# First router phase: PSUM banks of the logits per tile group, and the order of the rank read and the running expert count

A Trainium2 kernel in raw Bass, reviewed for correctness before it was run.

## The reference

~~~python
import numpy as np
import jax
import jax.numpy as jnp
def _softmax(x, axis=-1):
    return jax.nn.softmax(x, axis=axis)
def _gelu(x):
    return jax.nn.gelu(x, approximate=True)
def _silu(x):
    return jax.nn.silu(x)
def _sigmoid(x):
    return jax.nn.sigmoid(x)
def _layernorm(x, axis=-1, eps=1e-05):
    m = jnp.mean(x, axis=axis, keepdims=True)
    v = jnp.var(x, axis=axis, keepdims=True)
    return (x - m) / jnp.sqrt(v + eps)
def _scatter_add(tgt, idx, src, axis=0):
    return tgt.at[idx].add(src)
def _segment_sum(src, seg, n):
    return jax.ops.segment_sum(src, seg, n)
kernel_name = 'mk_macaron_d1_jaxref_r8_71a774'
def setup_inputs(seed: int=0):
    np.random.seed(seed)
    _w = jnp.asarray
    def _L0_attn_setup():
        import jax, jax.numpy as jnp
        import numpy as np
        from jax import lax
        BLOCKS = 16
        NUM_HEADS = 8
        KEY_DIM = 64
        WIDTH = 64
        D_MODEL = 256
        def _forward(x, conv_w, conv_b, wq, bq, wk, bk, wv, bv, wo, bo, proj_w, proj_b):
            N, T, D = x.shape
            xp = jnp.pad(x, ((0, 0), (2, 0), (0, 0)))
            qkv = lax.conv_general_dilated(xp, conv_w, window_strides=(1,), padding='VALID', dimension_numbers=('NWC', 'WIO', 'NWC')) + conv_b
            q, k, v = jnp.split(qkv, 3, axis=-1)
            block_len = T // BLOCKS
            qb = q.reshape(N * BLOCKS, block_len, WIDTH)
            kb = k.reshape(N * BLOCKS, block_len, WIDTH)
            vb = v.reshape(N * BLOCKS, block_len, WIDTH)
            qh = jnp.einsum('bsd,dhk->bshk', qb, wq) + bq
            kh = jnp.einsum('bsd,dhk->bshk', kb, wk) + bk
            vh = jnp.einsum('bsd,dhk->bshk', vb, wv) + bv
            scale = 1.0 / jnp.sqrt(jnp.asarray(KEY_DIM, qh.dtype))
            scores = jnp.einsum('bqhk,bshk->bhqs', qh * scale, kh)
            causal = jnp.tril(jnp.ones((block_len, block_len), bool))
            scores = jnp.where(causal[None, None], scores, jnp.asarray(-1000000000.0, scores.dtype))
            attn = jax.nn.softmax(scores, axis=-1)
            ctx = jnp.einsum('bhqs,bshk->bqhk', attn, vh)
            mha_out = jnp.einsum('bqhk,hko->bqo', ctx, wo) + bo
            mha_out = mha_out.reshape(N, T, WIDTH)
            out = mha_out @ proj_w + proj_b
            return out
        key = jax.random.key(seed)
        ks = jax.random.split(key, 8)
        N, T = (4, 512)
        s = lambda *sh: 0.02
        x = jax.random.normal(ks[0], (N, T, D_MODEL), jnp.float32)
        conv_w = jax.random.normal(ks[1], (3, D_MODEL, 3 * WIDTH), jnp.float32) * 0.02
        conv_b = jnp.zeros((3 * WIDTH,), jnp.float32)
        wq = jax.random.normal(ks[2], (WIDTH, NUM_HEADS, KEY_DIM), jnp.float32) * 0.05
        wk = jax.random.normal(ks[3], (WIDTH, NUM_HEADS, KEY_DIM), jnp.float32) * 0.05
        wv = jax.random.normal(ks[4], (WIDTH, NUM_HEADS, KEY_DIM), jnp.float32) * 0.05
        bq = jnp.zeros((NUM_HEADS, KEY_DIM), jnp.float32)
        bk = jnp.zeros((NUM_HEADS, KEY_DIM), jnp.float32)
        bv = jnp.zeros((NUM_HEADS, KEY_DIM), jnp.float32)
        wo = jax.random.normal(ks[5], (NUM_HEADS, KEY_DIM, WIDTH), jnp.float32) * 0.05
        bo = jnp.zeros((WIDTH,), jnp.float32)
        proj_w = jax.random.normal(ks[6], (WIDTH, D_MODEL), jnp.float32) * 0.05
        proj_b = jnp.zeros((D_MODEL,), jnp.float32)
        return dict(x=x, conv_w=conv_w, conv_b=conv_b, wq=wq, bq=bq, wk=wk, bk=bk, wv=wv, bv=bv, wo=wo, bo=bo, proj_w=proj_w, proj_b=proj_b)
    _L0_attn_in = _L0_attn_setup()
    def _L0_ffn_setup():
        import jax, jax.numpy as jnp
        import numpy as np
        from jax import lax
        TOP_K = 2
        NORM_TOPK = True
        W_SCALE = 0.02
        key = jax.random.key(seed)
        k1, k2, k3, k4 = jax.random.split(key, 4)
        B, S, D = (4, 256, 256)
        E, H = (8, 176)
        x = jax.random.normal(k1, (B, S, D), dtype=jnp.float32)
        gate_up_proj = jax.random.normal(k2, (E, 2 * H, D), dtype=jnp.float32) * W_SCALE
        down_proj = jax.random.normal(k3, (E, D, H), dtype=jnp.float32) * W_SCALE
        router_w = jax.random.normal(k4, (E, D), dtype=jnp.float32) * W_SCALE
        return {'x': x, 'gate_up_proj': gate_up_proj, 'down_proj': down_proj, 'router_w': router_w}
    _L0_ffn_in = _L0_ffn_setup()
    _d = {'L0_attn_x': _L0_attn_in['x'], 'L0_attn_conv_w': _L0_attn_in['conv_w'], 'L0_attn_conv_b': _L0_attn_in['conv_b'], 'L0_attn_wq': _L0_attn_in['wq'], 'L0_attn_bq': _L0_attn_in['bq'], 'L0_attn_wk': _L0_attn_in['wk'], 'L0_attn_bk': _L0_attn_in['bk'], 'L0_attn_wv': _L0_attn_in['wv'], 'L0_attn_bv': _L0_attn_in['bv'], 'L0_attn_wo': _L0_attn_in['wo'], 'L0_attn_bo': _L0_attn_in['bo'], 'L0_attn_proj_w': _L0_attn_in['proj_w'], 'L0_attn_proj_b': _L0_attn_in['proj_b'], 'L0_ffn_gate_up_proj': _L0_ffn_in['gate_up_proj'], 'L0_ffn_down_proj': _L0_ffn_in['down_proj'], 'L0_ffn_router_w': _L0_ffn_in['router_w']}
    _x0 = _d['L0_attn_x']
    _d['L0_attn_x'] = jax.random.normal(jax.random.fold_in(jax.random.key(seed), 1), (2, 2048, 256), dtype=_x0.dtype)
    del _x0
    return _d
def reference(L0_attn_x, L0_attn_conv_w, L0_attn_conv_b, L0_attn_wq, L0_attn_bq, L0_attn_wk, L0_attn_bk, L0_attn_wv, L0_attn_bv, L0_attn_wo, L0_attn_bo, L0_attn_proj_w, L0_attn_proj_b, L0_ffn_gate_up_proj, L0_ffn_down_proj, L0_ffn_router_w):
    def _L0_attn_ref(x, conv_w, conv_b, wq, bq, wk, bk, wv, bv, wo, bo, proj_w, proj_b):
        import jax, jax.numpy as jnp
        import numpy as np
        from jax import lax
        BLOCKS = 16
        NUM_HEADS = 8
        KEY_DIM = 64
        WIDTH = 64
        D_MODEL = 256
        def _forward(x, conv_w, conv_b, wq, bq, wk, bk, wv, bv, wo, bo, proj_w, proj_b):
            N, T, D = x.shape
            xp = jnp.pad(x, ((0, 0), (2, 0), (0, 0)))
            qkv = lax.conv_general_dilated(xp, conv_w, window_strides=(1,), padding='VALID', dimension_numbers=('NWC', 'WIO', 'NWC')) + conv_b
            q, k, v = jnp.split(qkv, 3, axis=-1)
            block_len = T // BLOCKS
            qb = q.reshape(N * BLOCKS, block_len, WIDTH)
            kb = k.reshape(N * BLOCKS, block_len, WIDTH)
            vb = v.reshape(N * BLOCKS, block_len, WIDTH)
            qh = jnp.einsum('bsd,dhk->bshk', qb, wq) + bq
            kh = jnp.einsum('bsd,dhk->bshk', kb, wk) + bk
            vh = jnp.einsum('bsd,dhk->bshk', vb, wv) + bv
            scale = 1.0 / jnp.sqrt(jnp.asarray(KEY_DIM, qh.dtype))
            scores = jnp.einsum('bqhk,bshk->bhqs', qh * scale, kh)
            causal = jnp.tril(jnp.ones((block_len, block_len), bool))
            scores = jnp.where(causal[None, None], scores, jnp.asarray(-1000000000.0, scores.dtype))
            attn = jax.nn.softmax(scores, axis=-1)
            ctx = jnp.einsum('bhqs,bshk->bqhk', attn, vh)
            mha_out = jnp.einsum('bqhk,hko->bqo', ctx, wo) + bo
            mha_out = mha_out.reshape(N, T, WIDTH)
            out = mha_out @ proj_w + proj_b
            return out
        return _forward(x, conv_w, conv_b, wq, bq, wk, bk, wv, bv, wo, bo, proj_w, proj_b)
    def _L0_ffn_ref(x, gate_up_proj, down_proj, router_w):
        import jax, jax.numpy as jnp
        import numpy as np
        from jax import lax
        TOP_K = 2
        NORM_TOPK = True
        W_SCALE = 0.02
        B, S, D = x.shape
        E = gate_up_proj.shape[0]
        h = x.reshape(-1, D)
        T = h.shape[0]
        logits = h @ router_w.T
        probs = jax.nn.softmax(logits.astype(jnp.float32), axis=-1)
        vals, idx = lax.top_k(probs, TOP_K)
        if NORM_TOPK:
            vals = vals / vals.sum(axis=-1, keepdims=True)
        combine = jnp.zeros((T, E), dtype=probs.dtype)
        combine = combine.at[jnp.arange(T)[:, None], idx].add(vals)
        def step(acc, per_expert):
            gup, dp, cw = per_expert
            gate, up = jnp.split(h @ gup.T, 2, axis=-1)
            y = jax.nn.silu(gate) * up @ dp.T
            return (acc + cw[:, None].astype(acc.dtype) * y, None)
        out, _ = lax.scan(step, jnp.zeros_like(h), (gate_up_proj, down_proj, combine.T))
        return out.reshape(B, S, D)
    x = L0_attn_x
    x = x + 0.5 * _L0_ffn_ref(_layernorm(x, axis=-1), L0_ffn_gate_up_proj, L0_ffn_down_proj, L0_ffn_router_w)
    x = x + _L0_attn_ref(_layernorm(x, axis=-1), L0_attn_conv_w, L0_attn_conv_b, L0_attn_wq, L0_attn_bq, L0_attn_wk, L0_attn_bk, L0_attn_wv, L0_attn_bv, L0_attn_wo, L0_attn_bo, L0_attn_proj_w, L0_attn_proj_b)
    x = x + 0.5 * _L0_ffn_ref(_layernorm(x, axis=-1), L0_ffn_gate_up_proj, L0_ffn_down_proj, L0_ffn_router_w)
    return x
_drawn_inputs = setup_inputs
def setup_inputs(seed=0):
    import zlib
    import numpy as np
    out = dict(_drawn_inputs(seed))
    spreads = {'L0_attn_conv_b': (0.0, 0.434),
     'L0_attn_bq': (0.0, 0.8),
     'L0_attn_bk': (0.0, 0.8),
     'L0_attn_bv': (0.0, 0.1),
     'L0_attn_bo': (0.0, 0.1),
     'L0_attn_proj_b': (0.0, 0.1)}
    factors = {'L0_attn_conv_w': 2.765,
     'L0_attn_wq': 8.0,
     'L0_attn_wk': 8.0,
     'L0_ffn_gate_up_proj': 5.4,
     'L0_ffn_down_proj': 5.086,
     'L0_ffn_router_w': 5.97}
    for name, (base, spread) in spreads.items():
        noise = np.random.default_rng([zlib.crc32(name.encode()), seed]).standard_normal(out[name].shape)
        drawn = base * np.exp(spread * noise) if base else spread * noise
        out[name] = jnp.asarray(drawn.astype(out[name].dtype))
    for name, factor in factors.items():
        out[name] = (out[name] * factor).astype(out[name].dtype)
    return out
~~~

## The kernel before

This version failed with a data race:

~~~text
PsumBankConflict: PSUM bank conflict (core 0): DVE READ(F) and the earlier PE WRITE(F) both use PSUM bank 4, partitions 0-31, and nothing orders them: the earlier instruction is PE instruction #38 and engine DVE is only synchronized with PE instructions through #34. Two engines may not access one 2048-byte PSUM bank within the same 32-partition quadrant at the same time, reads included and whether or not their bytes overlap (here partitions 0-127 on PE and 0-127 on DVE): the bank is one single-ported RAM per partition and the hardware does not arbitrate. On trn2 the NEFF runs to completion and NRT reports TRAINIUM_NC_ERROR_TYPE_PSUM_COLLISION (NRT_EXEC_COMPLETED_WITH_ERR, code 1004), a colliding read can return corrupted data and a colliding Activation or DVE write is mostly dropped; measured for every pairing of a PE write, an Activation read or write and a DVE read or write in one block, clean across quadrants and across banks. Order the two with a semaphore wait, or put them on different banks. (neuron-cc's scheduler fences such pairs, in a pass concourse does not run; Tile serializes the accesses to each PSUM bank.)
Prior Instruction I-6957 :  PE Matmult out=[dt.float32@F_set+64:[[512, 128], [1, 8]]] in=[dt.float32@rw_sb_set+8:[[16, 128], [1, 8]], dt.float32@hT_sb_set+128:[[512, 128], [1, 128]]] start_tensor_calc=False stop_tensor_calc=True tile_size=(128, 128) tile_position=(0, 0) 
[cut]
~~~

Parts that the change does not touch are left out, as marked.

~~~python
from contextlib import ExitStack
import numpy as np
import concourse.bass as bass
from concourse import mybir
ALU = mybir.AluOpType
ACT = mybir.ActivationFunctionType
AX = mybir.AxisListType
F32 = mybir.dt.float32
F32R = mybir.dt.float32r
BF16 = mybir.dt.bfloat16
F16 = mybir.dt.float16
I32 = mybir.dt.int32
P = 128
BATCH, SEQ, D = 2, 2048, 256
TOKENS = BATCH * SEQ
TILES = TOKENS // P
DC = D // P
E, TOPK = 8, 2
H = 176
GU = 2 * H
HA, HB = 128, H - 128
HBP, HT = 64, 96
HB2 = HBP + HB
A_AT, B_AT = DC * GU, DC * GU + D
EW = DC * GU + 2 * D
SLOT_TILES = (TOPK * TOKENS + E * (P - 1)) // P
SLOT_TILES += SLOT_TILES % 2
HROW = D + 2
REGION = TOKENS + P
SPARE_TILES = SLOT_TILES - TOPK * TOKENS // P
TAPS, W = 3, 64
NH, KD = 8, 64
SCALE = float(KD) ** -0.5
LG_AT = 3 * P
V_AT = TAPS * 2 * W
GATHER, COMBINE, POST = 8, 5, 5
HEAD_AT = [4 * (h % 2) + h // 2 for h in range(NH)]
GROUP = 8
GROUPS = TILES // GROUP
STATS = ((0, 4), (4, 4), (8, 8), (16, 8), (24, 8))
SEED_AFTER = {2: 2, 8: 3, 14: 4}
LEAD = 4
RANKS_AFTER = {20: 0, 25: 1, 30: 2}
HALF_WAY = TOKENS // 2
CHUNK = 4
CHUNKS = TILES // CHUNK
WEIGHTS_AFTER = {16: 0, 19: 1, 22: 2, 25: 3, 28: 4}
POOL_LOW = 4
EPS = 1e-5
MAGIC = 12582912.0
MASKED = -1e9
# ... lines 52 to 57 left out
class Steps:
    def __init__(self, eng, sem, gate=None):
        self.eng, self.sem, self.gate, self.n = eng, sem, gate, 0
    def did(self, instruction):
        instruction.then_inc(self.sem, 1)
        self.n += 1
# ... lines 64 to 67 left out
def macaron_kernel(nc, x, conv_w, conv_b, wq, wk, wvT, wo, bq, bk, bo, proj_w, proj_b, gupT, dpT, rwT,
                   out, h_dram, y_dram):
    ctx = ExitStack()
    with ctx:
        def sb(name, shape, dt=F32):
            return ctx.enter_context(nc.sbuf_tensor(name, shape, dt))
        def pb(name, banks):
            return ctx.enter_context(nc.psum_tensor(name, [P, 512 * banks], F32))
        def sem(name):
            return ctx.enter_context(nc.semaphore(name))
# ... lines 78 to 82 left out
        h_regions = nc.dram_tensor("h_regions", (E * REGION + SPARE_TILES * P, HROW), F32, kind="Internal").ap()
# ... lines 84 to 122 left out
        shared = sb("shared", [P, 3584])
        hT_sb = sb("hT_sb", [P, 2, D])
        lg = sb("lg", [P, TILES, E])
        pick1 = sb("pick1", [P, TILES, TOPK])
        oh = sb("oh", [P, TILES, TOPK, E])
        oh8 = sb("oh8", [P, GROUP, TOPK, E])
        sel_bf = sb("sel_bf", [P, TILES, E], BF16)
        wts = sb("wts", [P, TOPK, TILES])
        wtmp = sb("wtmp", [P, 2, TILES])
# ... lines 132 to 153 left out
        sel4 = sb("sel4", [P, 4, E], BF16)
        so_far = sb("so_far", [P, E], BF16)
        group_sum = sb("group_sum", [P, E])
        rank4 = sb("rank4", [P, 4, TOPK, E])
        place4 = sb("place4", [P, 4, TOPK])
# ... lines 159 to 172 left out
        RING = 4
        PAIRS = 4
# ... lines 175 to 187 left out
        def lane_num(j):
            return lane_halves[j // TILES][:, j % TILES, :]
        in_attention = Overlay(shared)
        qkh = in_attention.take(P, NH, P)
# ... lines 192 to 200 left out
        prec = sb("prec", [P, 2, NH])
        mhaT = sb("mhaT", [P, P])
        eps = sb("eps", [P, 1])
        astats = sb("astats", [P, 2, 6])
        moments = sb("moments", [P, 2, 2, 2])
        lnvar = sb("lnvar", [P, 2])
        arstd = sb("arstd", [P, 2])
        at = sb("at", [P, 2])
        shift = sb("shift", [P, 2])
        A = pb("A", 1)
        B = pb("B", 1)
        CC = pb("CC", 2)
        F = pb("F", 1)
        SS = pb("SS", 2)
        G = pb("G", 1)
        loaded = sem("loaded")
        made = sem("made")
        const = sem("const")
        phase = sem("phase")
        dve = sem("dve")
        pool_steps = sem("pool_steps")
        room = sem("room")
        w_in = [sem(f"w_in{k}") for k in range(2)]
        wprep = sem("wprep")
        projb = sem("projb")
        qk_scaled = sem("qk_scaled")
        a_chain = sem("a_chain")
        passed_pe = sem("passed_pe")
        high = sem("high")
        low = sem("low")
        first = {n: sem(f"first_{n}") for n in ("stats seed rstd normed transposed copied stored0 stored1 logits "
                                             "picked ranked counted lanes tiles table tokens").split()}
        x_in = [sem(f"x_in{g}") for g in range(CHUNKS)]
        R = [dict() for _ in range(2)]
        for L in range(2):
            for n in ("diff", "expd", "gate_pool", "weights_at", "g0", "g1", "g2", "g3", "rowsT", "rowsT_hi", "rowsT_lo", "gu", "silu",
                      "hid", "hidT", "hidT_hi", "hidT_lo",
                      "y", "y_sb", "st0", "st1", "st2", "st3", "dest"):
                if n not in (("dest",), ("weights_at",))[L]:
                    R[L][n] = sem(f"r{L}_{n}")
        T = {n: sem(f"a_{n}") for n in (
            "g0", "g1", "g2", "g3", "gate", "combined", "before", "after", "seed", "rstd", "normed", "xT",
            "xT_sb", "halo", "conv", "qk", "vhi", "qkv", "qkh", "qkh_sb", "vo", "vo_sb", "scores", "max", "exp", "rec",
            "norm", "prT", "prT_even", "prT_odd", "mha", "mhaT", "out", "res", "routed", "hrT", "hT", "logits", "lg",
            "picked", "ranked", "ranks_read", "dest", "counted", "pads_at", "row_table", "weights_table", "pads", "dummies",
            *(f"sent{q}" for q in range(GROUP)))}
        y_first = [sem(f"y_in{g}") for g in range(TILES // 2 - CHUNKS - RING)]
        written = sem("written")
        rw_in = sem("rw_in")
        final = sem("final")
        final_act = sem("final_act")
        scaled = sem("scaled")
        summed = sem("summed")
        passed_dve = sem("passed_dve")
        passed_pool = sem("passed_pool")
        ENGINES = 5
        block = ctx.enter_context(nc.Block())
        x_rows = x.rearrange("b s d -> (b s) d").rearrange("(i p) d -> p i d", p=P)
        out_rows = out.rearrange("b s d -> (b s) d").rearrange("(i p) d -> p i d", p=P)
        x_view = x_sb[:, :].rearrange("p (i d) -> p i d", d=D)
        w_view = w_lo[:, :].rearrange("p (e n) -> p e n", n=EW)
        halves = (slice(0, E // 2), slice(E // 2, E))
        w_loads = [[(w_view[:, of, 0:DC * GU], gupT[:, of, :]), (w_view[0:HA, of, A_AT:A_AT + D], dpT[0:HA, of, :]),
                    (w_view[0:HB, of, B_AT:B_AT + D], dpT[HA:H, of, :]),
                    (w_view[HBP:HB2, of, B_AT:B_AT + D], dpT[HA:H, of, :])] for of in halves]
        loads = [(conv_sb[:, :, :], conv_w), (convb_sb[:, 0:1], conv_b[0:2 * W, :]),
                  (cbv_sb[0:W, :], conv_b[2 * W:3 * W, :]), (wqk_sb[0:W, :], wq), (wqk_sb[W:2 * W, :], wk),
                 (bqk_sb[:, 0, :], bq.rearrange("a (m p) -> p (a m)", p=P)),
                 (bqk_sb[:, 1, :], bk.rearrange("a (m p) -> p (a m)", p=P)), (wvT_sb[:, :, :], wvT),
                 (wo_sb[:, :, :], wo), (bo_sb[:, :], bo), (proj_sb[0:W, :], proj_w), (proj_sb[W:2 * W, :], proj_w),
                 (projb_sb[0:1, :], proj_b), (projb_sb[32:33, :], proj_b)]
        N_CONST = 12 + BATCH + 6
        def weight_parts(e):
            for rows_of, at, width in ((P, 0, B_AT), (HB2, B_AT, D)):
                cols = bass.ds(e * EW + at, width)
                yield w_lo[0:rows_of, cols], w_hi[0:rows_of, cols], w_lo[0:rows_of, cols].bitcast(F32R)
        y_tokens = y_dram[0:TOPK * TOKENS, :].rearrange("(i p k) d -> p i (k d)", p=P, k=TOPK)
        def y_pairs(g):
            held, n = (w_lo[:, :], g) if g < 9 else (w_hi[:, :].bitcast(F32), g - 9)
            return held[:, n * 4 * D:(n + 1) * 4 * D].rearrange("p (i d) -> p i d", d=TOPK * D)
        def y_in(g):
            if g < len(y_first):
                return y_first[g], 16
            g -= len(y_first)
            return (x_in[g], 32) if g < CHUNKS else (R[1][f"g{g - CHUNKS}"], 16 * (SLOT_TILES // RING + 1))
        def x_tile(t):
            return x_sb[:, bass.ds(t * D, D)]
        def after(eng, sem, n):
            if not isinstance(n, int) or n > 0:
                eng.wait_ge(sem, n)
        FIRST_TURN, LAST_TURN = -GATHER, TILES + POST
        FIRST_RSTD = 1 - COMBINE
        PICKS = {9: (0, 4), 13: (4, 4), 17: (8, 4), 21: (12, 4), 25: (16, 4), 29: (20, 4), 31: (24, 2), 32: (26, 2),
                 35: (28, 2), 36: (30, 2)}
        MID, LATE = 32, 36
        SENDS = {**{b + 10: (b,) for b in range(16)}, 26: (16, 17), 27: (18, 19), 30: (20,), 31: (21, 22, 23),
                 32: (24, 25), 33: (26, 27), 35: (28, 29), 36: (30, 31)}
        def placed(i, at_end):
            now, before = PICKS.get(i), PICKS.get(i - 1)
            if at_end:
                return now if now and now[1] < 4 else None
            return before if before and before[1] == 4 else None
        def turns(turn):
            for i in range(FIRST_TURN, LAST_TURN):
                turn(i)
        BY_ACT = [t for t in range(TILES) if t % 8 in (2, 4, 7)]
        LOADED = 8
        ROUNDS = (SLOT_TILES - RING - 4) // RING
# ... lines 309 to 316 left out
        def is_tile(s):
            return not isinstance(s, int) or 0 <= s < SLOT_TILES
        def there(b):
            return 0 <= b < TILES
        def upto(n):
            return min(n, TILES)
        @block.sync
        def _(sp):
# ... lines 325 to 521 left out
        def _(a):
# ... lines 523 to 556 left out
            def attention():
                t = T
                def turn(i):
# ... lines 560 to 571 left out
                    if there(i - POST):
                        b = i - POST
                        a.wait_ge(t["hrT"], b + 1)
                        after(a, t["logits"], b)
                        a.activation(hT_sb[:, 0, :], A[:, D:2 * D], ACT.Copy).then_inc(t["hT"], 1)
                    if there(i + 2):
                        a.wait_ge(t["qk"], i + 3)
# ... lines 579 to 614 left out
            def attention_weights():
                a.activation(wqk_sb[0:W, :], wqk_sb[0:W, :], ACT.Copy, scale=SCALE).then_inc(qk_scaled, 1)
                a.activation(bqk_sb[:, 0, :], bqk_sb[:, 0, :], ACT.Copy, scale=SCALE).then_inc(qk_scaled, 1)
                a.wait_ge(wprep, 2)
                a.activation(wvo_hi[:, :], SS[:, 0:512], ACT.Copy).then_inc(wprep, 1)
                a.activation(wvo_sum[:, :], G[0:W + 1, 0:W], ACT.Copy).then_inc(wprep, 1)
            def first_norm():
                a.preload_act_table_set("natural_log_exp_and_others")
                def seed(c):
                    at, n = STATS[c]
                    a.wait_ge(first["stats"], c + 1)
                    a_steps.did(a.activation(lnv[:, at:at + n], mv[:, at:at + n, 1], ACT.Ln, bias=eps[:, 0:1]))
                    a_steps.wait()
                    a.activation(rstd[:, at:at + n], lnv[:, at:at + n], ACT.Exp, scale=-0.5).then_inc(first["seed"], 1)
# ... lines 629 to 646 left out
                for t in range(TILES):
                    a.wait_ge(first["transposed"], t + 1)
                    a.activation(hT_sb[:, t % 2, :], (A, B)[t % 2][:, 0:D], ACT.Copy).then_inc(first["copied"], 1)
                    if t in SEED_AFTER:
                        seed(SEED_AFTER[t])
# ... lines 652 to 683 left out
        def _(v):
# ... lines 685 to 696 left out
            def first_stats(c):
                at, n = STATS[c]
                for b in range(at, at + n):
                    if b % CHUNK == 0:
                        v.wait_ge(x_in[b // CHUNK], 16)
                    st.did(v.bn_stats(stats[:, b, :], x_tile(b)))
                st.wait()
                v.sem_inc(passed_dve, 1)
                for b in range(at, at + n):
                    ins = v.bn_aggr(mv[:, b, :], stats[:, b, :])
                ins.then_inc(first["stats"], 1)
            def add_experts(z, t, q, rows_in):
                v.wait_ge(z[f"g{q}"], rows_in)
                for k in range(TOPK):
                    st.did(v.scalar_tensor_tensor(out=x_tile(t), in0=yg[:, q, k, :], scalar=wts[:, k, t:t + 1],
                                                  in1=x_tile(t), op0=ALU.mult, op1=ALU.add))
                    st.wait()
                v.sem_inc(z["combined"], 1)
            def last_sum():
                by_dve = [t for t in range(TILES) if t not in BY_ACT]
                for pair in zip(by_dve[0::2], by_dve[1::2]):
                    done = []
                    for k in range(TOPK):
                        for n, t in enumerate(pair):
# ... lines 721 to 723 left out
                                v.wait_ge(dve, done[n])
                            ins = v.scalar_tensor_tensor(out=x_tile(t),
                                                         in0=y_pairs(t // 2)[:, t % 2, k * D:(k + 1) * D],
                                                         scalar=wts[:, k, t:t + 1], in1=x_tile(t),
                                                         op0=ALU.mult, op1=ALU.add)
                            if k == 0:
                                st.did(ins)
                                done.append(st.n)
                            else:
                                ins.then_inc(final, 1)
            def step(i):
                st.did(i)
                st.wait()
            def first_pick(g):
                of = slice(g * GROUP, (g + 1) * GROUP)
                wide = [P, GROUP, TOPK, E]
                ranks = erank[:, :].unsqueeze(1).unsqueeze(1).to_broadcast(wide)
                v.wait_ge(first["logits"], g + 1)
                step(v.tensor_copy(lg[:, of, :], F[:, of.start * E:of.stop * E].rearrange("p (i e) -> p i e", e=E)))
                for b in range(of.start, of.stop):
                    ins = v.max(best[:, b, :], lg[:, b, :])
                step(ins)
                step(v.tensor_tensor(oh[:, of, :, :], lg[:, of, :].unsqueeze(2).to_broadcast(wide),
                                     best[:, of, 0:TOPK].unsqueeze(3).to_broadcast(wide), ALU.is_equal))
                step(v.tensor_tensor(oh[:, of, :, :], oh[:, of, :, :], ranks, ALU.mult))
                step(v.tensor_reduce(pick1[:, of, 0], oh[:, of, 0, :], AX.X, ALU.min))
                step(v.tensor_tensor(oh8[:, :, 0, :], pick1[:, of, 0:1].to_broadcast([P, GROUP, E]),
                                     ranks[:, :, 0, :], ALU.is_equal))
                step(v.scalar_tensor_tensor(out=oh[:, of, 1, :], in0=oh8[:, :, 0, :], scalar=float(E),
                                            in1=oh[:, of, 1, :], op0=ALU.mult, op1=ALU.add))
                step(v.tensor_reduce(pick1[:, of, 1], oh[:, of, 1, :], AX.X, ALU.min))
                step(v.tensor_tensor(oh[:, of, :, :], pick1[:, of, :].unsqueeze(3).to_broadcast(wide), ranks,
                                     ALU.is_equal))
                st.did(v.tensor_tensor(sel_bf[:, of, :], oh[:, of, 0, :], oh[:, of, 1, :], ALU.add))
                st.wait()
                v.sem_inc(first["picked"], 1)
            def count_picks(g):
                of = slice(g * GROUP, (g + 1) * GROUP)
                v.wait_ge(first["ranked"], g + 1)
                step(v.tensor_reduce(group_sum[:, :], sel_bf[:, of, :].rearrange("p i e -> p e i"), AX.X, ALU.add))
                v.tensor_tensor(so_far[:, :], so_far[:, :], group_sum[:, :], ALU.add).then_inc(first["counted"], 1)
            def first_places(g):
                of = slice(g * GROUP, (g + 1) * GROUP)
                wide = [P, GROUP, TOPK, E]
                step(v.tensor_tensor(oh8[:, :, :, :], oh[:, of, :, :],
                                     CC[:, 512 + of.start * E:512 + of.stop * E].rearrange("p (i e) -> p i e", e=E)
                                     .unsqueeze(2).to_broadcast(wide), ALU.mult))
                step(v.tensor_reduce(rank1[:, of, :], oh8[:, :, :, :], AX.X, ALU.add))
                step(v.tensor_scalar(rank_tile[:, of, :], rank1[:, of, :], 0.5 - P / 2, 1.0 / P, ALU.add, ALU.mult))
                step(v.tensor_scalar(rank_tile[:, of, :], rank_tile[:, of, :], MAGIC, MAGIC, ALU.add, ALU.subtract))
                step(v.scalar_tensor_tensor(out=slane[:, of, :], in0=rank_tile[:, of, :], scalar=-float(P),
                                            in1=rank1[:, of, :], op0=ALU.mult, op1=ALU.add))
            def first_lanes(g, first_b, last_b):
                for b in range(g * GROUP + first_b, g * GROUP + last_b):
                    for k in range(TOPK):
                        ins = v.tensor_scalar(lane_num(TOPK * b + k), iota_f[:, :], slane[:, b, k:k + 1],
                                              number_off[:, b:b + 1], ALU.is_equal, ALU.mult)
                if last_b == GROUP:
                    ins.then_inc(first["lanes"], 1)
            def first_tiles(g):
                n = GROUP * TOPK
                v.tensor_tensor(tile_oh[:, g * n:(g + 1) * n, :],
                                iota_f[:, 0:SLOT_TILES].unsqueeze(1).to_broadcast([P, n, SLOT_TILES]),
                                stile[:, g * GROUP:(g + 1) * GROUP, :].rearrange("p i k -> p (i k)").unsqueeze(2)
                                .to_broadcast([P, n, SLOT_TILES]), ALU.is_equal).then_inc(first["tiles"], 1)
            def first_starts():
                v.wait_ge(first["ranked"], GROUPS + 1)
                step(v.tensor_copy(ecnt[:, :], CC[:, 512 + TILES * E:512 + (TILES + 1) * E]))
                step(v.tensor_scalar(etil[:, :], ecnt[:, :], P / 2 - 0.5, 1.0 / P, ALU.add, ALU.mult))
                step(v.tensor_scalar(etil[:, :], etil[:, :], MAGIC, MAGIC, ALU.add, ALU.subtract))
                step(v.tensor_tensor_scan(etcum[:, :], etil[:, :], zeros[:, 0:E], 0.0, ALU.add, ALU.add))
                step(v.tensor_tensor(start_tile[:, :], etcum[:, :], etil[:, :], ALU.subtract))
                step(v.tensor_tensor(starts, oh[:, :, :, :], start_tile[:, :].unsqueeze(1).unsqueeze(1)
                                     .to_broadcast([P, TILES, TOPK, E]), ALU.mult))
                step(v.tensor_reduce(stile[:, :, :], starts, AX.X, ALU.add))
                step(v.tensor_tensor(stile[:, :, :], stile[:, :, :], rank_tile[:, :, :], ALU.add))
            def low_part(e):
                for n, (whole, hi, lo) in enumerate(weight_parts(e)):
                    v.wait_ge(high, 2 * e + n + 1)
                    v.tensor_tensor(lo, whole, hi.bitcast(F32), ALU.subtract).then_inc(low, 1)
            def first_layer():
                r = R[0]
                for c in range(len(STATS)):
                    first_stats(c)
                first_pick(0)
                first_pick(1)
                count_picks(0)
                first_places(0)
                v.sem_inc(room, 1)
                first_lanes(0, 0, GROUP)
                first_pick(2)
                count_picks(1)
                first_places(1)
                v.sem_inc(room, 1)
                first_lanes(1, 0, GROUP)
                count_picks(2)
                first_places(2)
                low_part(POOL_LOW)
                v.sem_inc(room, 1)
                first_lanes(2, 0, GROUP // 2)
                first_pick(3)
                v.tensor_tensor(wtmp[:, 1, :], best[:, :, 1], best[:, :, 0], ALU.subtract).then_inc(r["diff"], 1)
                first_lanes(2, GROUP // 2, GROUP)
                count_picks(3)
                first_places(3)
                first_starts()
                for g in range(GROUPS - 1):
                    first_tiles(g)
                v.sem_inc(room, 1)
                first_lanes(3, 0, GROUP)
                first_tiles(3)
                step(v.tensor_tensor(eidw, etcum[0:1, :].unsqueeze(1).to_broadcast([1, SLOT_TILES, E]),
                                     iota_f[0:1, 0:SLOT_TILES].unsqueeze(2).to_broadcast([1, SLOT_TILES, E]),
                                     ALU.is_le))
                v.wait_ge(first["table"], 1)
                v.tensor_scalar(tok_i[:, :], CC[:, 0:SLOT_TILES], float(HALF_WAY), None, ALU.add
                                ).then_inc(first["tokens"], 1)
                step(v.tensor_reduce(eidf[:, :], eidw[:, :, 0:E - 1], AX.X, ALU.add))
                v.tensor_scalar(at_i[:, 0:SLOT_TILES], eidf[:, :], float(EW), None, ALU.mult
                                ).then_inc(r["weights_at"], 1)
                for e in range(POOL_LOW + 1, E):
                    low_part(e)
                v.wait_ge(wprep, 5)
                v.tensor_tensor(wvo_lo[:, :], SS[:, 0:512], wvo_hi[:, :].bitcast(F32), ALU.subtract).then_inc(wprep, 1)
                v.tensor_tensor(mha_bias[0:W, :], G[0:W, W:W + 1], bo_sb[:, :], ALU.add).then_inc(wprep, 1)
                v.scalar_tensor_tensor(out=slot_i[:, :, :], in0=stile[:, :, :], scalar=float(P), in1=slane[:, :, :],
# ... lines 850 to 857 left out
            def finish_route(L):
                r, t = R[L], T
                v.tensor_tensor(wtmp[:, 1, :], best[:, :, 1], best[:, :, 0], ALU.subtract).then_inc(r["diff"], 1)
                v.wait_ge(t["counted"], 1)
                step(v.tensor_copy(ecnt[:, :], G[:, D:D + E]))
                v.scalar_tensor_tensor(out=pad_i[:, :], in0=iota_f[0:1, 0:E], scalar=float(REGION), in1=ecnt[0:1, :],
# ... lines 864 to 870 left out
                step(v.tensor_tensor(skipped, passed[0:1, :, :],
                                     skip_rows[0:1, :].unsqueeze(1).to_broadcast([1, SLOT_TILES, E]), ALU.mult))
                step(v.tensor_reduce(eidf[:, :], skipped, AX.X, ALU.add))
                v.scalar_tensor_tensor(out=row_i[:, :], in0=iota_f[0:1, 0:SLOT_TILES], scalar=float(P),
                                       in1=eidf[:, :], op0=ALU.mult, op1=ALU.add).then_inc(t["row_table"], 1)
                step(v.tensor_reduce(expert_of[:, :], passed[:, :, 0:E - 1], AX.X, ALU.add))
                v.tensor_scalar(at_i[:, :], expert_of[0:1, :], float(EW), None, ALU.mult).then_inc(t["weights_table"], 1)
                finish_weights(r)
            def experts(r, send):
                v.sem_inc(r["hid"], 2)
                v.sem_inc(r["rowsT_lo"], 2)
                v.sem_inc(r["hidT_lo"], 2)
                st.did(v.memset(hid[:, :, H:], 0.0))
                st.wait()
                def hid_s(p, s):
# ... lines 886 to 917 left out
            def attention():
                t = T
                def pick(first, n):
                    at_4, slots = first % 4, slice(first % GROUP, first % GROUP + n)
                    of = slice(at_4, at_4 + n)
                    ranks = erank[:, :].unsqueeze(1).unsqueeze(1).to_broadcast([P, n, TOPK, E])
                    def step(i):
                        st.did(i)
                        st.wait()
                    v.wait_ge(t["lg"], first + n)
                    v.sem_inc(passed_dve, 1)
                    for j in range(at_4, at_4 + n):
                        ins = v.max(best[:, first - at_4 + j, :], lg4[:, j, :])
# ... lines 931 to 935 left out
                    v.tensor_tensor(hr[:, slots, D], y_row[:, first:first + n], zeros[:, 0:n], ALU.add)
                    step(v.tensor_reduce(pick4[:, of, 0], oh4[:, of, 0, :], AX.X, ALU.min))
                    step(v.tensor_tensor(rank4[:, of, 0, :], pick4[:, of, 0:1].to_broadcast([P, n, E]),
                                         ranks[:, :, 0, :], ALU.is_equal))
                    step(v.scalar_tensor_tensor(out=oh4[:, of, 1, :], in0=rank4[:, of, 0, :], scalar=float(E),
                                                in1=oh4[:, of, 1, :], op0=ALU.mult, op1=ALU.add))
                    v.tensor_tensor(hr[:, slots, D + 1], pick4[:, of, 0], iota_f[:, E:E + 1].to_broadcast([P, n]),
                                    ALU.add)
                    step(v.tensor_reduce(pick4[:, of, 1], oh4[:, of, 1, :], AX.X, ALU.min))
                    step(v.tensor_tensor(oh4[:, of, :, :], pick4[:, of, :].unsqueeze(3).to_broadcast([P, n, TOPK, E]),
                                         ranks, ALU.is_equal))
# ... lines 947 to 951 left out
                def read_ranks(first, n):
                    of = slice(first % 4, first % 4 + n)
                    v.wait_ge(t["ranked"], first + n)
                    v.tensor_tensor(rank4[:, of, :, :], oh4[:, of, :, :],
                                    G[:, D:D + n * E].rearrange("p (i e) -> p i e", e=E).unsqueeze(2)
# ... lines 957 to 972 left out
                def copy_logits(b):
                    v.wait_ge(t["logits"], b + 1)
                    v.tensor_tensor(lg4[:, b % 4, :], B[:, LG_AT:LG_AT + E], zeros[:, 0:E], ALU.add
                                    ).then_inc(t["lg"], 1)
                def turn(i):
                    u = i % GROUP
# ... lines 979 to 999 left out
                    if there(i):
                        v.wait_ge(t["scores"], i + 1)
                        v.tensor_reduce(nmax[:, u % 2, :], SS[:, :].rearrange("p (h s) -> p h s", s=P), AX.X, ALU.max,
                                        negate=True).then_inc(t["max"], 1)
                    if i in PICKS and i not in (MID, LATE):
# ... lines 1005 to 1007 left out
                    if there(i - 2):
                        b = i - 2
                        v.wait_ge(t["out"], b + 1)
                        st.did(v.tensor_tensor(x_tile(b), x_tile(b), G[:, 0:D], ALU.add))
                        st.wait()
                        v.sem_inc(t["res"], 1)
                        st.did(v.bn_stats(astats[:, 1, :], x_tile(b)))
                        st.wait()
                        v.sem_inc(passed_dve, 1)
                        v.bn_aggr(moments[:, u % 2, 1, :], astats[:, 1, :]).then_inc(t["after"], 1)
                    if i == MID:
# ... lines 1019 to 1033 left out
                    if there(i + COMBINE):
                        b, q = i + COMBINE, (u + COMBINE) % PAIRS
                        add_experts(t, b, q, 16 * TOPK // PAIRS * (b - q + PAIRS))
                        st.did(v.bn_stats(astats[:, 0, :], x_tile(b)))
                        st.wait()
                        v.sem_inc(passed_dve, 1)
                        v.bn_aggr(moments[:, u % 2, 0, :], astats[:, 0, :]).then_inc(t["before"], 1)
                    if there(i):
# ... lines 1042 to 1060 left out
                v.tensor_copy(ones_r[:, :], ones_bf[:, :]).then_inc(projb, 1)
                st.did(v.tensor_copy(projb_parts[:, :], zeros[:, 0:D]))
                st.wait()
                v.tensor_copy(projb_parts[0:1, :], projb_sb[0:1, :]).then_inc(projb, 1)
                st.did(v.tensor_copy(projb_parts[32:33, :], projb_sb[32:33, :]))
                st.wait()
                v.tensor_tensor(projb_parts[32:33, :], projb_sb[32:33, :], projb_parts[32:33, :].bitcast(F32),
                                ALU.subtract).then_inc(projb, 1)
                v.memset(so_far[:, :], 0.0)
                st.did(v.memset(moments[:, :, :, :], 1.0))
                v.memset(xT[:, 0, :, 0:TAPS - 1], 0.0).then_inc(const, 1)
                turns(turn)
            v.memset(so_far[:, :], 0.0)
            first_layer()
            experts(R[0], False)
# ... lines 1076 to 1080 left out
        def _(pe):
            at_regs = [[pe.alloc_register(f"weights_at{k}_{u}") for u in range(LOADED)] for k in range(2)]
            def weights_vo():
                for h in range(NH):
                    for half in range(2):
                        i = pe.matmul(SS[W * half:W * (half + 1), h * W:(h + 1) * W], wvT_sb[:, h, 0:W], wo_sb[:, h, :],
                                      start=True, stop=True)
                i.then_inc(wprep, 1)
# ... lines 1089 to 1099 left out
                        pe.wait_ge(final_act, n - 1)
                    pe.matmul(acc, ident[:, :], x_tile(t), start=True, stop=False)
                    for k in range(TOPK):
                        i = pe.matmul(acc, ident[:, :], y_pairs(t // 2)[:, t % 2, k * D:(k + 1) * D],
                                      start=False, stop=(k == TOPK - 1))
                    i.then_inc(summed, 1)
            def first_router():
                z = first
                def turn(t):
                    pe.wait_ge(z["normed"], t + 1)
                    pe.wait_ge(z["copied"], t + 1)
                    for c in range(DC):
                        i = pe.transpose((A, B)[t % 2][:, c * P:(c + 1) * P],
                                         h_rings[t // GROUP % 2][:, t % GROUP, c * P:(c + 1) * P], ident[:, :])
                    i.then_inc(z["transposed"], 1)
                def logits(t):
                    pe.wait_ge(z["copied"], t + 3)
                    for c in range(DC):
                        i = pe.matmul(F[:, t * E:(t + 1) * E], hT_sb[:, t % 2, c * P:(c + 1) * P],
                                      rw_sb[:, c * E:(c + 1) * E], start=(c == 0), stop=(c == DC - 1))
                    if t % GROUP == GROUP - 1:
                        i.then_inc(z["logits"], 1)
                turn(0)
                for t in range(1, TILES):
                    turn(t)
                    logits(t - 1)
                    if t in RANKS_AFTER:
                        first_ranks(RANKS_AFTER[t])
                logits(TILES - 1)
            def first_ranks(g):
                out = CC[:, 512 + g * GROUP * E:512 + (g + 1) * GROUP * E]
                pe.wait_ge(first["picked"], g + 1)
                after(pe, first["counted"], g)
                pe.matmul(out, before_bf[:, :], sel_bf[:, g * GROUP:(g + 1) * GROUP, :], start=True, stop=False,
                          skip_group_check=True)
                for j in range(GROUP - 1):
                    i = pe.matmul(out[:, (j + 1) * E:], ones_bf[:, :],
                                  sel_bf[:, g * GROUP + j, :].unsqueeze(1).to_broadcast([P, GROUP - 1 - j, E]),
                                  start=False, stop=False, skip_group_check=True)
                i = pe.matmul(out, ones_bf[:, :], so_far[:, :].unsqueeze(1).to_broadcast([P, GROUP, E]),
                              start=False, stop=True, skip_group_check=True)
                i.then_inc(first["ranked"], 1)
            def first_counts():
                pe.wait_ge(first["counted"], GROUPS)
                pe.matmul(CC[:, 512 + TILES * E:512 + (TILES + 1) * E], ones_bf[:, :], so_far[:, :], start=True,
                          stop=True, skip_group_check=True).then_inc(first["ranked"], 1)
            def first_table():
                n = GROUP * TOPK
# ... lines 1148 to 1154 left out
            def experts(r):
# ... lines 1156 to 1159 left out
                def load_at(first):
                    regs = at_regs[first // LOADED % 2]
                    pe.load(regs, at_i[0:1, first:first + LOADED])
                    return [pe.snap(reg, min_val=0, max_val=(E - 1) * EW) for reg in regs]
                def turn_rows(s):
                    pe.wait_ge(r[f"g{s % RING}"], 16 * (s // RING + 1))
# ... lines 1166 to 1187 left out
                def down(s, e):
                    u = s
                    pe.wait_ge(r["y_sb"], s + 1)
                    pe.wait_ge(r["hidT_lo"], s + 1 + 2)
                    acc = SS[:, 512 * (u % 2):512 * (u % 2) + D]
                    at_a, at_b = bass.ds(e + A_AT, D), bass.ds(e + B_AT, D)
                    pe.matmul(acc, hidA_hi[:, u % 2, :], w_hi[:, at_a], start=True, stop=False)
# ... lines 1195 to 1211 left out
            def attention():
                t = T
                def turn(i):
                    u = i % GROUP
                    if there(i + 2):
# ... lines 1217 to 1219 left out
                        after(pe, t["qkv"], b)
                        after(pe, t["lg"], i - POST)
                        pe.sem_inc(passed_pe, 1)
                        for k in range(TAPS):
# ... lines 1224 to 1310 left out
                    if i in PICKS:
# ... lines 1312 to 1323 left out
                        pe.matmul(G[:, D:D + n * E], ones_bf[:, :],
                                  so_far[:, :].unsqueeze(1).to_broadcast([P, n, E]), start=False, stop=True,
                                  skip_group_check=True).then_inc(t["ranked"], n)
                turns(turn)
                pe.wait_ge(t["dest"], TILES)
                pe.matmul(G[:, D:D + E], ones_bf[:, :], so_far[:, :], start=True, stop=True).then_inc(t["counted"], 1)
            pe.wait_ge(rw_in, 16)
            pe.wait_ge(const, 4)
# ... lines 1332 to 1351 left out
def kernel(**inputs):
# ... lines 1353 to 1377 left out
    for name, v in f32.items():
        v = _np.ascontiguousarray(v)
        arrays[f"in_{name}_dram"] = v
        args.append(nc.dram_tensor(f"in_{name}_dram", v.shape, _mybir.dt.from_np(v.dtype), kind="ExternalInput").ap())
    args.append(nc.dram_tensor("out_0_dram", (BATCH, SEQ, D), F32, kind="ExternalOutput").ap())
    args.append(nc.dram_tensor("h_rows", (TOKENS, D), F32, kind="Internal").ap())
    args.append(nc.dram_tensor("y_rows", (SLOT_TILES * P, D), F32, kind="Internal").ap())
# ... lines 1385 to 1388 left out
~~~

## The change

The first router should let the Vector engine pick experts for one group of eight tiles while the Tensor engine already computes the next group's logits. Each group's logits now go to their own PSUM bank (F, G, the upper half of SS, then F again), so that the copy out of one group never shares a bank with the matmuls of the next. The running count `so_far` is updated inside `first_places`, after the ranks have been read from CC. The signal that admits the next group's rank matmuls therefore also says that the CC bank is free. An unused semaphore is dropped.

~~~diff
--- before.py
+++ after.py
@@ -215,9 +215,8 @@
         G = pb("G", 1)
         loaded = sem("loaded")
         made = sem("made")
         const = sem("const")
-        phase = sem("phase")
         dve = sem("dve")
         pool_steps = sem("pool_steps")
         room = sem("room")
         w_in = [sem(f"w_in{k}") for k in range(2)]
@@ -253,8 +252,11 @@
         summed = sem("summed")
         passed_dve = sem("passed_dve")
         passed_pool = sem("passed_pool")
         ENGINES = 5
+        LOGITS = F, G, SS[:, 512:1024], F
+        def logits_of(t):
+            return LOGITS[t // GROUP][:, t % GROUP * E:(t % GROUP + 1) * E]
         block = ctx.enter_context(nc.Block())
         x_rows = x.rearrange("b s d -> (b s) d").rearrange("(i p) d -> p i d", p=P)
         out_rows = out.rearrange("b s d -> (b s) d").rearrange("(i p) d -> p i d", p=P)
         x_view = x_sb[:, :].rearrange("p (i d) -> p i d", d=D)
@@ -738,9 +740,9 @@
                 of = slice(g * GROUP, (g + 1) * GROUP)
                 wide = [P, GROUP, TOPK, E]
                 ranks = erank[:, :].unsqueeze(1).unsqueeze(1).to_broadcast(wide)
                 v.wait_ge(first["logits"], g + 1)
-                step(v.tensor_copy(lg[:, of, :], F[:, of.start * E:of.stop * E].rearrange("p (i e) -> p i e", e=E)))
+                step(v.tensor_copy(lg[:, of, :], LOGITS[g][:, 0:GROUP * E].rearrange("p (i e) -> p i e", e=E)))
                 for b in range(of.start, of.stop):
                     ins = v.max(best[:, b, :], lg[:, b, :])
                 step(ins)
                 step(v.tensor_tensor(oh[:, of, :, :], lg[:, of, :].unsqueeze(2).to_broadcast(wide),
@@ -756,19 +758,18 @@
                                      ALU.is_equal))
                 st.did(v.tensor_tensor(sel_bf[:, of, :], oh[:, of, 0, :], oh[:, of, 1, :], ALU.add))
                 st.wait()
                 v.sem_inc(first["picked"], 1)
-            def count_picks(g):
-                of = slice(g * GROUP, (g + 1) * GROUP)
-                v.wait_ge(first["ranked"], g + 1)
-                step(v.tensor_reduce(group_sum[:, :], sel_bf[:, of, :].rearrange("p i e -> p e i"), AX.X, ALU.add))
-                v.tensor_tensor(so_far[:, :], so_far[:, :], group_sum[:, :], ALU.add).then_inc(first["counted"], 1)
             def first_places(g):
                 of = slice(g * GROUP, (g + 1) * GROUP)
                 wide = [P, GROUP, TOPK, E]
+                v.wait_ge(first["ranked"], g + 1)
+                v.sem_inc(passed_dve, 1)
+                st.did(v.tensor_reduce(group_sum[:, :], sel_bf[:, of, :].rearrange("p i e -> p e i"), AX.X, ALU.add))
                 step(v.tensor_tensor(oh8[:, :, :, :], oh[:, of, :, :],
                                      CC[:, 512 + of.start * E:512 + of.stop * E].rearrange("p (i e) -> p i e", e=E)
                                      .unsqueeze(2).to_broadcast(wide), ALU.mult))
+                v.tensor_tensor(so_far[:, :], so_far[:, :], group_sum[:, :], ALU.add).then_inc(first["counted"], 1)
                 step(v.tensor_reduce(rank1[:, of, :], oh8[:, :, :, :], AX.X, ALU.add))
                 step(v.tensor_scalar(rank_tile[:, of, :], rank1[:, of, :], 0.5 - P / 2, 1.0 / P, ALU.add, ALU.mult))
                 step(v.tensor_scalar(rank_tile[:, of, :], rank_tile[:, of, :], MAGIC, MAGIC, ALU.add, ALU.subtract))
                 step(v.scalar_tensor_tensor(out=slane[:, of, :], in0=rank_tile[:, of, :], scalar=-float(P),
@@ -806,26 +807,22 @@
                 for c in range(len(STATS)):
                     first_stats(c)
                 first_pick(0)
                 first_pick(1)
-                count_picks(0)
                 first_places(0)
                 v.sem_inc(room, 1)
                 first_lanes(0, 0, GROUP)
                 first_pick(2)
-                count_picks(1)
                 first_places(1)
                 v.sem_inc(room, 1)
                 first_lanes(1, 0, GROUP)
-                count_picks(2)
                 first_places(2)
                 low_part(POOL_LOW)
                 v.sem_inc(room, 1)
                 first_lanes(2, 0, GROUP // 2)
                 first_pick(3)
                 v.tensor_tensor(wtmp[:, 1, :], best[:, :, 1], best[:, :, 0], ALU.subtract).then_inc(r["diff"], 1)
                 first_lanes(2, GROUP // 2, GROUP)
-                count_picks(3)
                 first_places(3)
                 first_starts()
                 for g in range(GROUPS - 1):
                     first_tiles(g)
@@ -1114,9 +1111,9 @@
                     i.then_inc(z["transposed"], 1)
                 def logits(t):
                     pe.wait_ge(z["copied"], t + 3)
                     for c in range(DC):
-                        i = pe.matmul(F[:, t * E:(t + 1) * E], hT_sb[:, t % 2, c * P:(c + 1) * P],
+                        i = pe.matmul(logits_of(t), hT_sb[:, t % 2, c * P:(c + 1) * P],
                                       rw_sb[:, c * E:(c + 1) * E], start=(c == 0), stop=(c == DC - 1))
                     if t % GROUP == GROUP - 1:
                         i.then_inc(z["logits"], 1)
                 turn(0)
~~~

## The check

The check is the build for the chip, then a run in the instruction-level simulator with its race detector on. The run must end, and the outputs must be finite and agree with the reference within bounds. The ways it can end:

A. it passes
B. a data race: two accesses to the same memory (SBUF, PSUM or DRAM) that nothing orders, a PSUM bank conflict among them
C. a semaphore race: a wait that different increments can meet, or an increment or clear that is not ordered with a wait and can change what the wait sees
D. deadlock or hang: instructions wait on each other for ever, whether the build finds the cycle, the simulator stops, or the run times out
E. NaN or inf turns up in an output or on the way
F. wrong values: finite, but they differ from the reference by more than the check allows
G. a read of memory that was never written or still holds another tile's data, or an access out of bounds
H. the build refuses the kernel: no space, an operand or instruction that the hardware rules do not allow, or a check of the builder such as low-precision accumulation
I. the chip stops the program with an error

## The review, before the run

**Logits banks (F, G, SS upper half).** PE writes group g through `logits_of(t)`. DVE reads it in `first_pick(g)` after `v.wait_ge(first["logits"], g + 1)`. The signal rides on the last matmul of tiles 7, 15, 23 and 31.
- While DVE copies F (group 0), PE writes G. While DVE reads G, PE writes SS columns 512 on. While DVE reads SS, PE writes F. The Trainium skill's PSUM page forbids two engines in one bank and quadrant even at different columns, and adjacent groups no longer share a bank.
- F is reused by group 3. Its first write is `logits(24)`, issued after `turn(25)`. At t = 20 PE has already run `first_ranks(0)`, which does `pe.wait_ge(first["picked"], g + 1)`. `picked` is raised after `st.wait()`, so group 0's copy is complete.
- G is next written by `weights_vo`. The old message numbers `logits(8)`, c = 1, as PE instruction #38: 20 transposes plus 18 matmuls. So no PE matmul runs before the router, and `weights_vo` comes later. `first_ranks(1)` at t = 25 has waited for `picked` 2.
- `weights_vo` uses SS columns 0 to 511, which is the other bank. `down` uses the upper bank much later, and `first_ranks(2)` at t = 30 has waited for `picked` 3.
- F after group 3: `first_ranks(3)` must wait for `picked` 4. Its call site is not shown.

**CC upper bank.** All rank groups share it. The old code raised `counted` before DVE read the ranks, which would have been a second conflict. Now `step(v.tensor_tensor(oh8...CC...))` waits for completion before the `so_far` add raises `counted`. `first_ranks(g+1)` waits for `counted` g+1, and `first_counts` waits for 4. The table result is in CC's lower bank.

**so_far and group_sum.** PE reads `so_far` before raising `ranked`, and DVE waits for `ranked` g+1 before updating it. The previous add is complete by then, because PE waited for `counted` g before raising `ranked`. That same chain covers rewriting `group_sum`. The reduce now uses `st.did` without its own wait, but the following `step` waits for both increments before the add reads `group_sum`. Counts per partition reach at most 32, exact in bf16.

**Deadlock.** PE stops are t = 20 (`picked` 1), t = 25 (`picked` 2, `counted` 1), t = 30 (`picked` 3, `counted` 2), then `picked` 4, `counted` 3, then `counted` 4 in `first_counts`.
- DVE runs pick 0, pick 1, places 0 (`ranked` 1), pick 2 (`logits` 3, available at t = 24), places 1 (`ranked` 2), places 2 (`ranked` 3), pick 3, places 3.
- Every wait is met by an earlier step of the other engine.
- Totals match: `ranked` ends at 5, `counted` at 4, `picked` at 4.

**Accumulation.** Each tile's pair of matmuls opens with `start=(c == 0)` and closes before the next. Clearing the bank's written bits leaves finished columns' data intact. All 64 columns read have been written.

**Shapes.** `SS[:, 512:1024]` is an access pattern sliced again, as `out[:, (j + 1) * E:]` already is. `LOGITS[g][:, 0:GROUP * E]` matches `lg[:, of, :]`.

**hT_sb and A/B.** Reuse is still ordered by `transposed` and `copied`. The added `sem_inc(passed_dve, 1)` has no visible wait.

**Least trust.** The old run stopped at the first group's copy, so it proves nothing about the later first-layer code, including overlays such as `starts` and `lane_halves`. Removing `phase` is safe only if no omitted line names it. `ENGINES` remains, also with no visible use. Neither point shows a concrete fault.

A 70%, B 14%, C 2%, D 3%, E 1%, F 4%, G 2%, H 4%, I 0%.

Forecast: A

## The result

The version passed the check. It also gave the right result on a Trainium2 chip.

## Why

**What the earlier run fixes.** In the message of the version before, the PE write goes to F at element 64, and the weights start at `rw_sb` element 8. That is tile 8 with c = 1.

Counting transposes and matmuls, `logits(t)` occupies PE instructions 5 + 4t and 6 + 4t, up to `logits(19)`, after which `first_ranks(0)` is issued. Tile 7 is then #33 and #34, and tile 8 is #37 and #38. DVE was ordered through #34, the matmul that carries `i.then_inc(z["logits"], 1)`. So nothing kept the copy of group 0 from reading bank F while PE wrote group 1 in the same bank. The columns differed, but the Trainium skill's PSUM page makes the bank and quadrant the unit of conflict.

**Logits banks now.** `LOGITS = F, G, SS[:, 512:1024], F` gives neighbouring groups different banks. Group 3 returns to F with `logits(24)`, issued after `turn(25)`. At t = 20 PE has run `first_ranks(0)`, whose first wait is `pe.wait_ge(first["picked"], g + 1)`. DVE raises that only after the copy out of F was waited for inside `step`.

The third bank matters. With F and G alternating, group 2 would start in F with `logits(16)` at t = 17, before the wait at t = 20. No wait printed in `turn` or `logits` names `picked`, so the old conflict could return there. That variant was not run.

**After the router.** `first_counts` waits for `counted` to reach `GROUPS`. The fourth `counted` comes from `first_places(3)`, which follows `first_pick(3)` on DVE. Any PE work behind that wait is ordered after the last logits copy.

**Ranks in CC.** All rank groups use the upper bank of CC. The read `step(v.tensor_tensor(oh8[:, :, :, :], oh[:, of, :, :],` completes before the `so_far` add raises `counted`. `first_ranks(g + 1)` waits for `counted` at g + 1 before its first write. In the version before, `count_picks(g)` raised `counted` ahead of that read, so for groups 0, 1 and 3 nothing visible kept PE out of the bank. For group 2, `first_ranks(3)` also waited for `picked` 4, which DVE raises after that read. No run shows that conflict, because the printed failure comes earlier.

**`so_far` and `group_sum`.** PE has read `so_far` before it raises `ranked`, and `first_places` begins with `v.wait_ge(first["ranked"], g + 1)`. The reduce into `group_sum` is counted with `st.did`, and the next `step` waits before the add reads it. Rewriting `group_sum` is ordered by the `counted` and `ranked` chain. A partition's count per expert is at most 32, exact in bf16.

**Progress.** In code order, PE raises `logits` 1 and 2 before its stop at t = 20, and `logits` 3 at t = 24 before its stop at t = 25. DVE raises `picked` 2 before it waits for `ranked` 1, and `picked` 3 before it waits for `ranked` 2. Each of these waits is met by an earlier step of the other engine.

**Not settled.** No run separates the bank change from the reordering, so the evidence does not show that both were needed. What the added `v.sem_inc(passed_dve, 1)` is for cannot be read from the printed lines.

## On a chip

The version also gave the right result on the chip. The Trainium skill's PSUM page says that colliding reads near the edge of the overlap window can be wrong without an error being raised, so a run without an error does not by itself prove the ordering; the waits have to. A simulator pass alone leaves real engine timing open; how closely the simulator models it is shown nowhere above.

## The review in hindsight

The forecast was right. The deciding step was tying the old message to `logits(8)`, c = 1, and then checking the one bank that holds two groups of logits. "At t = 20 PE has already run `first_ranks(0)`" gives the wait that lies before `logits(24)`. The review also saw that moving the `so_far` add behind the read of CC closes a second opening that the message did not mention.

One point stays open on the printed lines. For F after group 3 the review leaned on `first_ranks(3)`, with the remark "Its call site is not shown." The printed `first_counts` waits for `counted` to reach `GROUPS`. That value follows `first_pick(3)` in DVE order, so this is a second wait that orders the PE work behind it; but the call site of `first_counts` is not shown either, so which later PE work stands behind these waits cannot be read.

The review did not say why three banks are used where two would keep neighbours apart; counting `logits(16)` against the wait at t = 20 shows it.

## What to carry to other kernels

When a producer runs ahead of a consumer in PSUM, give neighbouring groups different banks, because two engines on disjoint columns of one bank and quadrant can still collide. Then find, for each bank that comes round again, the wait that stands before its first new write, and count whether it comes early enough. Where one semaphore both publishes a result and frees a bank, raise it only after the last read of that bank has completed.
